# A change to a kernel

A Trainium2 kernel in Tile for eight cores. Each change is traced through the code before it is run; then its result is given, and at the end why.

## The inputs

From the reference program:

~~~python
kernel_name = 'mk_conv_preact_d2_conv_nchw64_956b12'
_drawn_inputs = setup_float32
def setup_float32(seed: int = 0):
    np.random.seed(seed)
    _w = jnp.asarray
    def _rec_inputs():
        import jax
        import jax.numpy as jnp
        _gk = jax.random.key(0)
        x = -7.109e-05 + 0.9999 * jax.random.normal(jax.random.fold_in(_gk, 1), (16, 64, 256, 256), jnp.float32)
        return x
    x = _rec_inputs()
    def _L0_conv_setup():
        import jax, jax.numpy as jnp
        import numpy as np
        N_HEADS = 4
        key = jax.random.key(0)
        k1, k2, k3 = jax.random.split(key, 3)
        x = jax.random.normal(k1, (16, 64, 256, 256), dtype=jnp.float32)
        weight_re = jax.random.normal(k2, (4, 16, 16, 32, 17), dtype=jnp.float32) * 0.01
        weight_im = jax.random.normal(k3, (4, 16, 16, 32, 17), dtype=jnp.float32) * 0.01
        bias = jnp.zeros((64, 1, 1), dtype=jnp.float32)
        return {'x': x, 'weight_re': weight_re, 'weight_im': weight_im, 'bias': bias}
    _L0_conv_all = _L0_conv_setup()
    _L0_conv_in = {k: v for k, v in _L0_conv_all.items() if k in ('weight_re', 'weight_im', 'bias', )}
    del _L0_conv_all
    def _L1_conv_setup():
        import jax, jax.numpy as jnp
        import numpy as np
        B, C, H, W = (64, 64, 64, 64)
        EPS = 1e-05
        key = jax.random.key(0)
        k1, k2 = jax.random.split(key)
        xs = 0.5 * jax.random.normal(k1, (B, C - 1, H, W), dtype=jnp.float32)
        x0 = jnp.sqrt(1.0 + jnp.sum(xs * xs, axis=1, keepdims=True))
        x = jnp.concatenate([x0, xs], axis=1)
        gamma = 0.5 + jax.random.uniform(k2, (C - 1,), dtype=jnp.float32)
        beta = 0.05 * jax.random.normal(jax.random.fold_in(key, 7), (C - 1,), dtype=jnp.float32)
        return {'x': x, 'gamma': gamma, 'beta': beta}
    _L1_conv_all = _L1_conv_setup()
    _L1_conv_in = {k: v for k, v in _L1_conv_all.items() if k in ('gamma', 'beta', )}
    del _L1_conv_all
    return {
        "x": x,
        "L0_conv_weight_re": _L0_conv_in["weight_re"],
        "L0_conv_weight_im": _L0_conv_in["weight_im"],
        "L0_conv_bias": _L0_conv_in["bias"],
        "L1_conv_gamma": _L1_conv_in["gamma"],
        "L1_conv_beta": _L1_conv_in["beta"],
    }
def setup_float32(seed=0):
    import zlib
    import numpy as np
    out = dict(_drawn_inputs(seed))
    spreads = {'L0_conv_bias': (0.0, 0.1)}
    factors = {'L0_conv_weight_re': 6.432, 'L0_conv_weight_im': 6.292, 'L1_conv_beta': 2.694}
    for name, (base, spread) in spreads.items():
        noise = np.random.default_rng([zlib.crc32(name.encode()), seed]).standard_normal(out[name].shape)
        drawn = base * np.exp(spread * noise) if base else spread * noise
        out[name] = jnp.asarray(drawn.astype(out[name].dtype))
    for name, factor in factors.items():
        out[name] = (out[name] * factor).astype(out[name].dtype)
    return out
def setup_inputs():
    return {k: jnp.asarray(v).astype(jnp.bfloat16) for k, v in setup_float32(0).items()}
~~~

## The kernel

This version passes the check below. Parts that the changes do not touch are left out, as marked.

~~~python
from contextlib import ExitStack
import numpy as np
import ml_dtypes
import concourse.replica_groups as rg
from concourse import bass, mybir
from concourse.kernels.custom_comms.operand import get_peer_info
from concourse.libnrt import PhysicalAddress
ALL = [list(range(8))]
HW = 65536.0
BF = ml_dtypes.bfloat16
def input_shard_spec():
    r8 = ("core_a", "core_b", "hbm")
    return {
        "x": (r8, None, None, None),
        "L0_conv_weight_re": (None, None, None, r8, None),
        "L0_conv_weight_im": (None, None, None, r8, None),
    }
def _consts():
    p = np.arange(128)
    ky = np.arange(17)
    w = np.arange(256)
    q = np.arange(32)
    kx = 4 * (q // 4) + 2 * (q % 2) + (q // 2) % 2
    F = np.zeros((128, 2, 2, 32))
# ... lines 25 to 28 left out
    G = np.zeros((128, 2, 2, 34))
# ... lines 30 to 45 left out
    M = np.zeros((34, 2, 256))
# ... lines 47 to 54 left out
    H = (c[:, None] == c[None, :]) * (half == 0)[:, None] / 16.0
# ... lines 56 to 77 left out
def kernel(tc, ins, outs):
    nc = tc.nc
    f32, bf = mybir.dt.float32, mybir.dt.bfloat16
    AF = mybir.ActivationFunctionType
    OP = mybir.AluOpType
    AX = mybir.AxisListType
    x, out = ins["x"], outs[0]
    wre, wim = ins["L0_conv_weight_re"], ins["L0_conv_weight_im"]
    bias, gamma, beta = ins["L0_conv_bias"], ins["L1_conv_gamma"], ins["L1_conv_beta"]
    pid = nc.sync.partition_id()
    act, tsc, stt = nc.scalar.activation, nc.vector.tensor_scalar, nc.vector.scalar_tensor_tensor
    tt, mm = nc.vector.tensor_tensor, nc.tensor.matmul
    fg_np, cb_np, mb_np, cf_np, tb_np = _consts()
    NCH = 16
    nc.scalar.preload_act_table_set("natural_log_exp_and_others")
    with ExitStack() as top, tc.sbuf_pool(name="keep", bufs=1) as keep, tc.sbuf_pool(name="xp", bufs=1) as xp:
        cb = keep.tile([128, 640], bf, name="cb")
        mb = keep.tile([34, 2, 256], bf, name="mb")
        idb = cb[:, 0:128]
        Ez = cb[:, 128:640].rearrange("p (i j m) -> p i j m", i=2, j=2)
        rows = keep.tile([128, 3, 128], f32, name="rows")
        brow = keep.tile([128, 64], f32, name="brow")
        ones = keep.tile([128, 128], f32, name="ones")
        dr = keep.tile([128, 8, 3], f32, name="dr")
        kk_ = keep.tile([128, 2], f32, name="kk_")
        ksc = keep.tile([128, 1], f32, name="ksc")
        xt = [[xp.tile([128, 4, 512], bf, name=f"x{b}_{k}") for k in range(NCH)] for b in range(2)]
        def ximg(b, c):
            return xt[b][c // 4][:, c % 4, :]
        def pix(ap):
            return ap.rearrange("c (p j) w -> p c (j w)", j=2)
        with tc.sbuf_pool(name="mid", bufs=1) as mid:
            wpool = ExitStack()
            wp = wpool.enter_context(tc.sbuf_pool(name="wp", bufs=1, side="right"))
            fg = wp.tile([128, 264], bf, name="fg")
            F = fg[:, 0:128].rearrange("p (j k) -> p j k", j=2)
            G = fg[:, 128:264].rearrange("p (a h k) -> p a h k", a=2, h=2)
            Ws = [wp.tile([128, 16, 68], bf, name=f"Ws{i}") for i in range(2)]
            Wb = [wp.tile([128, 34, 8, 16], bf, name=f"W{i}") for i in range(2)]
            cf = mid.tile([128, 656], f32, name="cf")
            idf, P2, P2a, H, Sg = (cf[:, 128 * i : 128 * i + 128] for i in range(5))
            sgn, bm, hm = cf[:, 640:641], cf[:, 641:643], cf[:, 648:656]
            biasT = mid.tile([128, 1], f32, name="biasT")
            gamT = mid.tile([128, 1], f32, name="gamT")
            betT = mid.tile([128, 1], f32, name="betT")
            onesb = mid.tile([128, 128], bf, name="onesb")
            bbN = mid.tile([1, 64], f32, name="bbN")
            tab = mid.tile([128, 188], bf, name="tab")
            eps = mid.tile([128, 1], f32, name="eps")
            ssq = mid.tile([128, 64], f32, name="ssq")
            Xs = mid.tile([128, 8, 152], bf, name="Xs")
            Xr = mid.tile([128, 8, 152], bf, name="Xr")
            DZ = mid.tile([128, 16, 512], bf, name="DZ")
            nc.vector.memset(ones[:], 1.0)
            nc.vector.memset(eps[:], 1e-5)
            nc.vector.memset(gamT[:], 1.0)
            nc.vector.memset(betT[:], 0.0)
            nc.vector.memset(onesb[:], 1.0)
            nc.vector.memset(brow[:], 0.0)
            RING = 9
            ring = [DZ[:, 2 * j : 2 * j + 2, :] for j in range(8)]
            def mkD(u, eng):
                src = xt[u // 16][u % 16][:].rearrange("p (c e) w -> p c e w", e=2)
                dst = ring[u % RING]
                for cs, op in ((((0, 1), OP.add), ((1, 2), OP.subtract)) if u % 16 == 0 else (((0, 2), OP.subtract),)):
                    cs = slice(*cs)
                    eng.tensor_tensor(out=dst[:, cs, :], in0=src[:, cs, 0, :], in1=src[:, cs, 1, :], op=op)
            with tc.sbuf_pool(name="pa", bufs=1) as pa, tc.psum_pool(name="psA", bufs=1) as psA:
                Zt = [
                    DZ[:].rearrange("p a b -> p (a b)").rearrange("p (h k c) -> p h k c", h=2, k=64),
                    pa.tile([128, 2, 64, 64], bf, name="Zt1")[:],
                ]
                scr = [pa.tile([128, 1024], bf, name=f"scr{i}") for i in range(2)]
                Xps = psA.tile([128, 4, 512], f32, name="Xps")
                cfb = pa.tile([128, 656], bf, name="cfb")
# ... lines 153 to 195 left out
                sx = mid.tile([128, 2, 4], f32, name="sx")
                m1 = mid.tile([128, 2, 4], f32, name="m1")
                r1 = mid.tile([128, 2], f32, name="r1")
                dc = mid.tile([128, 2], f32, name="dc")
                ssd = mid.tile([128, 2, 32], f32, name="ssd")
                for b in range(2):
                    for g in range(16):
                        last = b == 1 and g == 15
                        z = psA.tile([128, 4, 2, 64], f32, name="z", bufs=3)
                        if last:
                            z2 = psA.tile([128, 4, 2, 64], f32, name="z", bufs=3)
# ... lines 207 to 225 left out
                        else:
                            nc.vector.tensor_copy(out=dst, in_=src)
                        for e in range(2):
                            pr = b * 32 + 2 * g + e
                            pc = xt[b][g][:, 2 * e : 2 * e + 2, :].rearrange("p c w -> p (c w)")
                            if e == 0 or (b == 1 and g in (6, 12)):
                                act(out=scr[e][:], in_=pc, func=AF.Square, accum_out=ssq[:, pr : pr + 1])
                            else:
                                stt(
                                    out=scr[1][:], in0=pc, scalar=1.0, in1=pc, op0=OP.mult, op1=OP.mult,
                                    accum_out=ssq[:, pr : pr + 1],
                                )
                    st = psA.tile([128, 36], f32, name="st")
                    sxb, m1b, r1b = sx[:, b, :], m1[:, b, :], r1[:, b : b + 1]
                    def stage2(o, kk, cols):
                        for t in range(4):
                            part, hf = t // 2, t % 2
                            lhs = Zt[b][:, hf, part * 32 + 2 * kk : part * 32 + 2 * kk + 2, :]
                            mm(o, lhsT=lhs, rhs=G[:, part, hf, cols], start=t == 0, stop=t == 3)
                    stage2(st[:, 2:3], 0, slice(0, 1))
                    nc.vector.tensor_copy(out=sxb[:, 0:1], in_=st[:, 2:3])
                    for kk in range(16):
                        stage2(Xps[:, 2 * b + kk // 8, (kk % 8) * 34 : (kk % 8) * 34 + 34], kk, slice(0, 34))
                        if kk == 4:
                            mm(st[:, 0:1], lhsT=P2a, rhs=sxb[:, 0:1], start=True, stop=True)
                            tsc(out=m1b[:, 0:1], in0=st[:, 0:1], scalar1=0.5 / HW, scalar2=None, op0=OP.mult)
                            tt(out=m1b[:, 1:2], in0=m1b[:, 0:1], in1=m1b[:, 0:1], op=OP.mult)
                        if kk == 7:
                            mm(st[:, 4:36], lhsT=ones[:], rhs=ssq[:, 32 * b : 32 * b + 32], start=True, stop=True)
                            stt(
                                out=ssd[:, b, :], in0=st[:, 4:36], scalar=1.0, in1=P2[:, 0:64].rearrange("p (n e) -> p n e", e=2)[:, :, 0],
                                op0=OP.mult, op1=OP.mult, accum_out=sxb[:, 1:2],
                            )
                            stt(
                                out=m1b[:, 2:3], in0=sxb[:, 1:2], scalar=0.5 / HW, in1=m1b[:, 1:2], op0=OP.mult,
                                op1=OP.subtract,
                            )
                            act(out=m1b[:, 1:2], in_=m1b[:, 2:3], func=AF.Ln, bias=eps[:])
                            act(out=r1b, in_=m1b[:, 1:2], func=AF.Exp, scale=-0.5)
                            act(out=m1b[:, 3:4], in_=m1b[:, 1:2], func=AF.Exp, scale=0.5)
                    for h in range(2):
                        xo = Xs[:, 4 * h : 4 * h + 4, 68 * b : 68 * b + 68]
                        xi = Xps[:, 2 * b + h, 0:272].rearrange("p (s f) -> p s f", s=4)
                        if h == 0:
                            act(out=xo, in_=xi, func=AF.Copy, scale=r1b)
                        else:
                            tsc(out=xo, in0=xi, scalar1=r1b, scalar2=None, op0=OP.mult)
                    stt(out=dc[:, b : b + 1], in0=m1b[:, 0:1], scalar=-HW, in1=sxb[:, 0:1], op0=OP.mult, op1=OP.add)
                    tsc(out=sxb[:, 2:3], in0=m1b[:, 3:4], scalar1=2.0, scalar2=None, op0=OP.mult)
                    tsc(out=sxb[:, 3:4], in0=m1b[:, 0:1], scalar1=2.0, scalar2=None, op0=OP.mult)
                    tt(out=Xs[0:64, 0, 68 * b : 68 * b + 1], in0=dc[0:64, b : b + 1], in1=r1[0:64, b : b + 1], op=OP.mult)
                    nc.vector.tensor_copy(out=Xs[:, :, 136 + 8 * b : 144 + 8 * b].bitcast(f32), in_=sxb.unsqueeze(1).to_broadcast([128, 8, 4]))
            for u in (0, 1, 2, 5, 6):
                mkD(u, nc.gpsimd)
            nc.gpsimd.tensor_tensor(out=bbN[:], in0=bbN[:], in1=brow[0:1, :], op=OP.add)
            nc.gpsimd.tensor_scalar(out=bbN[:], in0=bbN[:], scalar1=HW, scalar2=None, op0=OP.mult)
            with tc.collective(replica_groups=ALL, shared_outs=[Xr[:]], sems=1) as cc:
                inc = cc.remote_dma_broadcast_einops(Xr[:].bitcast(f32), Xs[:].bitcast(f32), remote_sem=cc.sems[0], rearrange="R p S f -> S p R f")
                cc.wait_inc(cc.sems[0], inc, acquire=[Xr[:]])
            E_ = mybir.EngineType
            with tc.sbuf_pool(name="pb", bufs=1, reuse_waits="tile") as pb, tc.manual_schedule(engines={E_.Pool}):
# ... lines 287 to 291 left out
                Xq = pbx.tile([128, 8, 4, 2, 17], bf, name="Xq")
                tsc(out=Xq[:, :, :, 0, :], in0=xv[:, :, :, 1, :], scalar1=-1.0, scalar2=None, op0=OP.mult)
                act(out=Xq[:, :, :, 1, :], in_=xv[:, :, :, 0, :], func=AF.Copy)
                Ys = pb.tile([128, 8, 2, 68], bf, name="Ys")
                Yr = pb.tile([128, 8, 2, 68], bf, name="Yr")
                wq = pbx.tile([128, 8, 2, 68], bf, name="wq")
                def modes(t, i):
                    return t[:, 68 * i : 68 * i + 68].unsqueeze(1).unsqueeze(1).to_broadcast([128, 8, 2, 68])
                def flat16(ap):
                    return ap.rearrange("p r b f -> p (r b) f")
                sxr, e2r, ir1, m1r = (
                    Xr[:, :, 136:152].bitcast(f32).rearrange("p r (b i) -> p r b i", b=2)[:, :, :, i] for i in range(4)
                )
                for kh in range(2):
                    cs = slice(34 * kh, 34 * kh + 34)
                    tt(
                        out=wq[:, :, :, cs], in0=xd[:, :, :, cs],
                        in1=tab[:, cs].unsqueeze(1).unsqueeze(1).to_broadcast([128, 8, 2, 34]), op=OP.mult,
                    )
                    nc.gpsimd.tensor_tensor(
                        out=wq[:, :, :, cs], in0=wq[:, :, :, cs], in1=ir1.unsqueeze(3).to_broadcast([128, 8, 2, 34]), op=OP.mult
                    )
                bt = pb.tile([128, 4], f32, name="bt")
                base = pb.tile([128, 2, 8, 2], f32, name="base")
                c2 = pb.tile([128, 8, 2], f32, name="c2")
                e2e = pb.tile([128, 8, 2], f32, name="e2e")
                tsc(out=bt[:, 0:1], in0=biasT[:], scalar1=HW, scalar2=bm[:, 0:1], op0=OP.mult, op1=OP.mult)
                tt(out=bt[:, 1:2], in0=bt[:, 0:1], in1=biasT[:], op=OP.mult)
                tsc(out=bt[:, 3:4], in0=biasT[:], scalar1=2.0, scalar2=None, op0=OP.mult)
                tt(out=bt[:, 2:3], in0=bt[:, 3:4], in1=bm[:, 0:1], op=OP.mult)
                tsc(out=base[:, 0], in0=sxr, scalar1=bm[:, 0:1], scalar2=bt[:, 0:1], op0=OP.mult, op1=OP.add)
                tsc(out=base[:, 1], in0=sxr, scalar1=bt[:, 2:3], scalar2=bt[:, 1:2], op0=OP.mult, op1=OP.add)
                tsc(out=c2[:], in0=m1r, scalar1=bt[:, 3:4], scalar2=None, op0=OP.add)
                tsc(out=e2e[:], in0=e2r, scalar1=0.5 / HW, scalar2=None, op0=OP.mult)
                Wl = [w_[:].rearrange("p m g o -> p m (g o)") for w_ in Wb]
                sa = pb.tile([128, 2, 16], f32, name="sa")
                sr = pb.tile([128, 8, 2, 16], f32, name="sr")
                tA = pbx.tile([128, 16, 68], bf, name="tA")
                sk = pb.tile([128, 2, 16], f32, name="sk")
                with tc.psum_pool(name="psB", bufs=1, reuse_waits="tile") as psB:
                    ye = [psB.tile([128, 32], f32, name=f"ye{kh}") for kh in range(2)]
                    for kh in range(2):
                        yp = psB.tile([128, 16, 32], f32, name=f"yp{kh}")
# ... lines 335 to 344 left out
                        act(out=yd[:, :, :, 0:16], in_=ysrc, func=AF.Copy)
                        nc.vector.tensor_copy(out=yd[:, :, :, 16], in_=ye[kh][:].rearrange("p (g a) -> p g a", a=2))
                        cs = slice(34 * kh, 34 * kh + 34)
                        tAk, Yk = tA[:, :, cs], flat16(Ys[:])[:, :, cs]
                        tt(
                            out=tAk, in0=Yk, in1=tab[:, 68 + 34 * kh : 102 + 34 * kh].unsqueeze(1).to_broadcast([128, 16, 34]),
                            op=OP.mult,
# ... lines 352 to 374 left out
                YT = k2.tile([34, 2, 32, 64], bf, name="YT")
                w_sb = k2.tile([128, 2, 512], f32, name="w_sb")
                ck_sb = k2.tile([128, 2, 512], bf, name="ck_sb")
                pcs = ExitStack()
                pc = pcs.enter_context(tc.sbuf_pool(name="pc", bufs=1, side="right", reuse_waits="tile"))
                ring.append(pc.tile([128, 2, 512], bf, name="D8")[:])
                Tp = [k2.tile([128, 512], bf, name=f"Tp{i}") for i in range(2)]
                cst = pb.tile([128, 8], f32, name="cst")
                arow = pb.tile([128, 128], f32, name="arow")
                arb = pb.tile([128, 128], bf, name="arb")
                VT = pb.tile([34, 2, 32], bf, name="VT")
                S = pb.tile([128, 2, 16], f32, name="S")
                S12 = pb.tile([128, 2, 16], f32, name="S12")
                t1 = pb.tile([128, 16], f32, name="t1")
                t2_ = pb.tile([128, 16], f32, name="t2_")
                t3 = pb.tile([128, 16], f32, name="t3")
                junk = pb.tile([128, 16], f32, name="junk")
                mg = pb.tile([128, 16], f32, name="mg")
                r2 = pb.tile([128, 16], f32, name="r2")
                v = pb.tile([128, 16], f32, name="v")
# ... lines 395 to 397 left out
                vals = pb.tile([128, 4], f32, name="vals")
                dgb = pb.tile([128, 128], bf, name="dgb")
                dg = pc.tile([128, 3, 128], f32, name="dg")
                ab = pb.tile([128, 4], f32, name="ab")
                am = pb.tile([128, 2, 2], bf, name="am")
                acc = pc.tile([128, 2, 512], f32, name="acc")
                ut = pc.tile([128, 2, 512], f32, name="ut")
                tm = pb.tile([128, 2, 512], f32, name="tm")
                d2 = pb.tile([128, 4], f32, name="d2")
                E_ = mybir.EngineType
# ... lines 408 to 410 left out
                ):
                    sm = psC.tile([128, 128], f32, name="sm")
                    sp, mp, mq = sm[:, 0:32].rearrange("p (a b) -> p a b", a=2), sm[:, 32:36], sm[:, 36:40]
                    rp = psC.tile([128, 4, 128], f32, name="rp")
                    al_ = [psC.tile([128, 512], f32, name=f"al{b}") for b in range(2)]
                    al1 = [al_[1][:, 0:256], rp[:, 0:2, :].rearrange("p a b -> p (a b)")]
                    va = sm[0:34, 64:128].rearrange("p (b s h) -> p b s h", b=2, s=16)
                    def synth(pool, spool, lhs, nm, bufs=2, vb=2):
                        vp = pool.tile([128, 256], f32, name=nm, bufs=bufs)
                        for i in range(2):
                            for part in range(2):
                                o = i * 64 + part * 32
                                mm(vp[o : o + 32, :], lhsT=lhs(i), rhs=mb[:, part, :], start=True, stop=True)
                        vs = spool.tile([128, 256], bf, name="vs", bufs=vb)
                        act(out=vs[:], in_=vp[:], func=AF.Copy)
                        return vs
                    def addE(dst, vs, i, start, stop):
                        for j in range(2):
                            d_ = dst[j] if isinstance(dst, list) else dst[:, 256 * j : 256 * j + 256]
                            mm(d_, lhsT=Ez[:, i, j, :], rhs=vs[:], start=start, stop=stop and (j == 1 or isinstance(dst, list)))
                    def spread(g, eng):
                        b, q = g // 4, g % 4
                        yt = psC.tile([34, 4, 128], f32, name="yt", bufs=2)
                        for e in range(4):
                            s_, kh = 2 * q + e // 2, e % 2
                            mm(yt[:, e, :], lhsT=Yr[:, s_, b, 34 * kh : 34 * kh + 34], rhs=idb, start=True, stop=True)
                        if eng == "later":
                            return yt
                        spread_copy(g, yt)
                    def spread_copy(g, yt):
                        b, q = g // 4, g % 4
                        dst = YT[:, b, 8 * q : 8 * q + 8, :].rearrange("p k c -> p (k c)")
                        src = yt[:].rearrange("p e m -> p (e m)")
                        act(out=dst, in_=src, func=AF.Copy)
                    full = slice(0, 512)
                    halves = (slice(0, 256), slice(256, 512))
                    def diag_act(b, q):
                        da = pb.tile([128, 1, 128], bf, name="da", bufs=12)
                        act(out=da[:, 0, :], in_=idb, func=AF.Copy, scale=arow[:, 64 * b + 2 * q : 64 * b + 2 * q + 1])
                        return [(da, 0)]
                    def diag_dve(b, q):
                        da = pb.tile([128, 1, 128], bf, name="da", bufs=12)
                        tsc(out=da[:, 0, :], in0=idb, scalar1=rp[:, 3, 64 * b + 2 * q : 64 * b + 2 * q + 1], scalar2=None, op0=OP.mult)
                        return (da, 0)
                    def diag_pool(b, q, n):
                        da = pb.tile([128, 4, 128], bf, name="dp", bufs=5)
                        ar = arb[:, 64 * b + 2 * q : 64 * b + 2 * (q + n)].rearrange("p (q e) -> p q e", e=2)[:, :, 0:1]
                        nc.gpsimd.tensor_tensor(
                            out=da[:, 0:n, :], in0=idb.unsqueeze(1).to_broadcast([128, n, 128]),
                            in1=ar.to_broadcast([128, n, 128]), op=OP.mult,
                        )
                        return [(da, e) for e in range(n)]
                    def pe_alpha(b, q, dg_, hs=(0, 1)):
                        (da, e), rhs = dg_, ring[(16 * b + q // 2) % RING][:, q % 2, :]
                        if b == 0:
                            mm(al_[0][:], lhsT=da[:, e, :], rhs=rhs, start=q == 0, stop=False)
                            return
                        for h in hs:
                            mm(al1[h], lhsT=da[:, e, :], rhs=rhs[:, 256 * h : 256 * h + 256], start=q == 0, stop=False)
                    def warm(n, w=512):
                        for _ in range(n):
                            mm(al_[1][:, 0:w], lhsT=idb, rhs=ximg(0, 0)[:, 0:w], start=True, stop=True)
                    def head(b, src, h):
                        act(out=tm[:, b, h], in_=src, func=AF.Relu, scale=rmm, bias=cst[:, b : b + 1])
                        stt(out=ut[:, b, h], in0=tm[:, b, h], scalar=2.0 + 2e-5, in1=tm[:, b, h], op0=OP.add, op1=OP.mult)
                    def a_root(b, h):
                        act(out=ut[:, b, h], in_=ut[:, b, h], func=AF.Ln, bias=cst[:, 5:6])
                        act(out=acc[:, b, h], in_=ut[:, b, h], func=AF.Exp, scale=0.5)
                    def v_sum(b, h):
                        tt(out=acc[:, b, h], in0=tm[:, b, h], in1=acc[:, b, h], op=OP.add)
                    def a_dist(b, h):
                        act(out=acc[:, b, h], in_=acc[:, b, h], func=AF.Ln, bias=cst[:, 6:7])
                    def d_sq(b, h, i):
                        stt(
                            out=ck_sb[:, b, h], in0=acc[:, b, h], scalar=1.0, in1=acc[:, b, h], op0=OP.mult, op1=OP.mult,
                            accum_out=d2[:, i : i + 1],
                        )
                    def a_rinv(b, h):
                        act(out=ut[:, b, h], in_=ut[:, b, h], func=AF.Exp, scale=-0.5)
                    def p_coef(b):
                        nc.gpsimd.tensor_tensor(out=ck_sb[:, b, :], in0=acc[:, b, :], in1=ut[:, b, :], op=OP.mult)
                    def p_w(b):
                        g = nc.gpsimd
                        g.tensor_tensor(out=w_sb[:, b, :], in0=tm[:, b, :], in1=w_sb[:, b, :], op=OP.add)
                        g.tensor_scalar(
                            out=w_sb[:, b, :], in0=w_sb[:, b, :], scalar1=1.0 + 1e-5, scalar2=cst[:, 3:4], op0=OP.add, op1=OP.mult
                        )
                    def x00(b):
                        addE(x0p[b], vs["x"], b, False, True)
                        act(
                            out=w_sb[:, b, :], in_=x0p[b][:], func=AF.Identity,
                            scale=rows[:, 0, 64 * b : 64 * b + 1], bias=rows[:, 1, 64 * b : 64 * b + 1],
                        )
                    def step_bias():
                        nc.gpsimd.tensor_tensor(
                            out=YT[0:1, :, 0, :], in0=YT[0:1, :, 0, :], in1=bbN[:].unsqueeze(1).to_broadcast([1, 2, 64]),
                            op=OP.add,
                        )
                    for u in (4, 7, 8):
                        mkD(u, nc.gpsimd)
                    nc.gpsimd.memset(cst[:, 5:6], 2e-5 + 1e-10)
                    nc.gpsimd.memset(cst[:, 6:7], 1.0 + 1e-5)
                    for g in range(6):
                        spread(g, "a")
                        if g in (1, 2, 3):
                            warm(1, 256)
                    bs = base[:].rearrange("p a r b -> p a (r b)")
                    nc.vector.tensor_reduce(out=S[:], in_=sr[:].rearrange("p r a b -> p a b r"), axis=AX.X, op=OP.add)
                    tt(out=t1[:], in0=c2[:].rearrange("p r b -> p (r b)"), in1=S[:, 1, :], op=OP.mult)
                    tt(out=t2_[:], in0=bs[:, 1, :], in1=S[:, 0, :], op=OP.add)
                    tt(out=S12[:, 0, :], in0=bs[:, 0, :], in1=S[:, 1, :], op=OP.add)
                    tt(out=S12[:, 1, :], in0=t2_[:], in1=t1[:], op=OP.add)
                    mm(sm[:, 0:32], lhsT=P2, rhs=S12[:].rearrange("p a b -> p (a b)"), start=True, stop=True)
                    yts = [spread(g, "later") for g in (6, 7)]
                    x0p = [psX.tile([128, 512], f32, name="xq", bufs=2) for b in range(2)]
                    for b in range(2):
                        mm(x0p[b][:], lhsT=idb, rhs=ximg(b, 0), start=True, stop=False)
                    warm(1)
                    tsc(out=mg[:], in0=sp[:, 0, :], scalar1=0.5 / HW, scalar2=None, op0=OP.mult)
                    tt(out=t2_[:], in0=mg[:], in1=mg[:], op=OP.mult)
                    stt(out=t3[:], in0=sp[:, 1, :], scalar=0.5 / HW, in1=t2_[:], op0=OP.mult, op1=OP.subtract)
                    tt(out=t3[:], in0=t3[:], in1=e2e[:].rearrange("p r b -> p (r b)"), op=OP.add)
                    act(out=t3[:], in_=t3[:], func=AF.Ln, bias=eps[:])
                    act(out=r2[:], in_=t3[:], func=AF.Exp, scale=-0.5)
                    stt(out=t1[:], in0=S12[:, 0, :], scalar=1.0 / HW, in1=mg[:], op0=OP.mult, op1=OP.subtract)
                    selh, sel0, sel1 = (tab[:, 137 + 16 * i : 153 + 16 * i] for i in range(3))
                    stt(out=junk[:], in0=mg[:], scalar=1.0, in1=selh, op0=OP.mult, op1=OP.mult, accum_out=nmg)
                    tt(out=mgo, in0=biasT[:], in1=nmg, op=OP.subtract)
                    stt(out=junk[:], in0=t1[:], scalar=1.0, in1=r2[:], op0=OP.mult, op1=OP.mult, accum_out=v[:, 0:1])
                    mm(mp[:, 0:1], lhsT=H, rhs=v[:, 0:1], start=True, stop=True)
                    for g in (6, 7):
                        spread_copy(g, yts[g - 6])
                    warm(1)
                    stt(out=junk[:], in0=r2[:], scalar=1.0, in1=selh, op0=OP.mult, op1=OP.mult, accum_out=r2o)
                    tt(out=sr2, in0=r2o, in1=sgn, op=OP.mult)
                    stt(out=junk[:], in0=r2[:], scalar=1.0, in1=sel0, op0=OP.mult, op1=OP.mult, accum_out=ro[:, 0:1])
                    tt(out=vals[:, 0:1], in0=sr2, in1=mp[:, 0:1], op=OP.mult)
                    tsc(out=dgb[:], in0=idb, scalar1=vals[:, 0:1], scalar2=None, op0=OP.mult)
                    mm(rp[:, 3, :], lhsT=onesb[:], rhs=dgb[:], start=True, stop=True)
                    warm(1)
                    nc.vector.tensor_copy(out=v[:, 0:1], in_=mp[:, 0:1])
                    tt(out=v[:, 1:2], in0=v[:, 0:1], in1=v[:, 0:1], op=OP.mult)
                    mm(mq[:, 1:2], lhsT=Sg, rhs=v[:, 1:2], start=True, stop=True)
                    act(out=arb[:], in_=rp[:, 3, :], func=AF.Copy)
                    dl = [diag_dve(0, q) for q in range(2)]
                    nc.vector.tensor_copy(out=arow[:], in_=rp[:, 3, :])
                    dl += [diag_act(0, q)[0] for q in range(2, 4)] + diag_pool(0, 4, 4)
                    tsc(out=v[:, 2:3], in0=mq[:, 1:2], scalar1=1e-5, scalar2=None, op0=OP.max)
                    dls = [dl]
                    act(out=v[:, 2:3], in_=v[:, 2:3], func=AF.Ln)
                    act(out=rmm, in_=v[:, 2:3], func=AF.Exp, scale=-0.5)
                    for q in range(8):
                        pe_alpha(0, q, dl[q])
                    tt(out=mus, in0=v[:, 0:1], in1=sgn, op=OP.mult)
                    stt(out=junk[:], in0=r2[:], scalar=1.0, in1=sel1, op0=OP.mult, op1=OP.mult, accum_out=ro[:, 1:2])
                    for b in range(2):
                        tsc(out=am[:, b, :], in0=bm, scalar1=mus, scalar2=ro[:, b : b + 1], op0=OP.mult, op1=OP.mult)
                    tt(out=ab[:, 0:1], in0=vals[:, 0:1], in1=mgo, op=OP.mult)
                    tsc(out=ab[:, 2:4], in0=bm, scalar1=ab[:, 0:1], scalar2=None, op0=OP.mult)
                    tt(out=mu, in0=v[:, 0:1], in1=rmm, op=OP.mult)
                    tt(out=vals[:, 1:2], in0=gamT[:], in1=r2o, op=OP.mult)
                    tt(out=nmg, in0=nmg, in1=betT[:], op=OP.add)
                    stt(out=vals[:, 2:3], in0=vals[:, 1:2], scalar=-1.0, in1=nmg, op0=OP.mult, op1=OP.mult)
                    stt(out=vals[:, 3:4], in0=gamT[:], scalar=-1.0, in1=mu, op0=OP.mult, op1=OP.mult)
                    for i in range(3):
                        tsc(out=dg[:, i, :], in0=idf, scalar1=vals[:, i + 1 : i + 2], scalar2=None, op0=OP.mult)
                    for u in range(9, 13):
                        mkD(u, nc.vector)
                    def diags(G):
                        b, q = G // 4, 8 * (G % 4)
                        if G in (5,):
                            return diag_pool(b, q, 4) + diag_pool(b, q + 4, 4)
                        return diag_pool(b, q, 4) + [diag_act(b, q + j)[0] for j in range(4, 8)]
                    def step_rows():
                        mm(mq[:, 2:4], lhsT=ones[:], rhs=ab[:, 2:4], start=True, stop=True)
                        mm(
                            rp[:, 0:3, :].rearrange("p a b -> p (a b)"), lhsT=ones[:],
                            rhs=dg[:].rearrange("p a b -> p (a b)"), start=True, stop=True,
                        )
                        act(out=rows[:], in_=rp[:, 0:3, :], func=AF.Copy)
                    def step_va():
                        for b_ in range(2):
                            for s_ in range(8):
                                for kh in range(2):
                                    mm(
                                        va[:, b_, 2 * s_ + kh, :], lhsT=Yr[:, s_, b_, 34 * kh : 34 * kh + 34],
                                        rhs=am[:, b_, :], start=True, stop=True,
                                    )
                        nc.vector.tensor_copy(out=VT[:], in_=va.rearrange("p b s h -> p b (s h)"))
                    def step_cst():
                        for b_ in range(2):
                            tsc(out=cst[:, b_ : b_ + 1], in0=mq[:, 2 + b_ : 3 + b_], scalar1=rmm, scalar2=-1.0 - 1e-5, op0=OP.mult, op1=OP.add)
                        tsc(out=cst[:, 2:3], in0=rows[:, 2, 0:1], scalar1=-1.0, scalar2=1.0, op0=OP.mult, op1=OP.add)
                        nc.vector.reciprocal(out=cst[:, 3:4], in_=cst[:, 2:3])
                    def x1_xq(b, c, i, vs_, pool, bufs):
                        xq = pool.tile([128, 512], f32, name="xq", bufs=bufs)
                        mm(xq[:], lhsT=idb, rhs=ximg(b, c), start=True, stop=False)
                        addE(xq, vs_, i, False, True)
                        return xq
                    def x1_T0(b, c, xq, T):
                        bc = 64 * b + c
                        act(out=T[:], in_=xq[:], func=AF.Identity, scale=rows[:, 0, bc : bc + 1], bias=rows[:, 1, bc : bc + 1])
                    def T_w(b, c, T):
                        bc = 64 * b + c
                        stt(out=T[:], in0=w_sb[:, b, :], scalar=rows[:, 2, bc : bc + 1], in1=T[:], op0=OP.mult, op1=OP.add)
                    def T_c(b, T):
                        tt(out=T[:], in0=T[:], in1=ck_sb[:, b, :], op=OP.mult)
                    def T_mid(b, c, T):
                        T_w(b, c, T)
                        T_c(b, T)
                    vs = {}
                    steps = {
                        5: [step_rows, step_bias],
                        7: [step_va],
                        9: [step_cst],
                        11: [lambda: vs.update(a=synth(psC, pb, lambda i: VT[:, i, :], "yt", vb=3))],
                        12: [
                            lambda: vs.update(x=synth(psC, pb, lambda i: YT[:, i, :, 0], "yt", vb=3)),
                            lambda: vs.update(p=synth(psC, pb, lambda i: YT[:, 0, :, 4 + i], "yt", vb=3)),
                        ],
                        14: [lambda: x00(0), lambda: x00(1)],
                        15: [lambda: addE(al_[0], vs["a"], 0, False, True)],
                        16: [lambda: head(0, al_[0][:], full), lambda: a_root(0, full)],
                        18: [lambda: a_rinv(0, full)],
                        23: [lambda: v_sum(0, full), lambda: a_dist(0, full)],
                        24: [lambda: p_w(0)],
                        25: [lambda: d_sq(0, full, 0), lambda: p_coef(0)],
                    }
                    for G in range(8):
                        for g in {0: (1,), 1: (2,), 2: (3,), 3: (4,), 4: (5, 6, 7)}.get(G, ()):
                            dls.append(diags(g))
                        for j in range(4):
# ... lines 643 to 646 left out
                            if u >= 4 and RING <= u + RING < 32:
                                mkD(u + RING, nc.gpsimd if u + RING in (14, 22, 28) else nc.vector)
                            for f_ in steps.get(u, []):
                                f_()
# ... lines 651 to 658 left out
                    h0, h1 = halves
                    head(1, al1[0], h0)
                    a_root(1, h0)
                    v_sum(1, h0)
                    head(1, al1[1], h1)
                    p_w(1)
                    a_dist(1, h0)
                    a_root(1, h1)
                    d_sq(1, h0, 1)
                    v_sum(1, h1)
                    a_dist(1, h1)
                    d_sq(1, h1, 2)
                    with tc.collective(replica_groups=ALL, shared_outs=[dr[:]], sems=1) as cc:
                        inc = cc.remote_dma_broadcast_einops(
                            dr[:], d2[:, 0:3], remote_sem=cc.sems[0], repeat="R p f -> S p R f"
                        )
                        cc.wait_inc(cc.sems[0], inc, acquire=[dr[:]])
                    x1_T0(0, 4, pre[0], Tp[0])
                    T_mid(0, 4, Tp[0])
                    a_rinv(1, full)
                    p_coef(1)
                    x1_T0(0, 5, pre[1], Tp[1])
                pcs.close()
        with tc.sbuf_pool(name="pd", bufs=1, reuse_waits="tile") as pd, tc.psum_pool(
            name="psD", bufs=1, reuse_waits="tile"
        ) as psD:
            NR = 4
            slots = [[pd.tile([128, 2, 512], bf, name=f"sl{q}_{r}") for r in range(1, 8)] for q in range(NR)]
            order = list(range(4, 64)) + [1, 2, 3, 0]
            live = {}
            def d_front(b, h):
                c, i = order[h], h % 2
                if i == 0:
                    live["vs"] = synth(psD, pd, lambda ii: YT[:, b, :, order[h + ii]], "vp")
                T = None
                if c:
                    T = Tp[h % 4] if h % 4 < 2 else pd.tile([128, 512], bf, name="T", bufs=2)
                xq = x1_xq(b, c, i, live["vs"], *((psX, 2) if h % 4 < 2 else (psD, 2)))
                if c:
                    x1_T0(b, c, xq, T)
                    T_mid(b, c, T)
                return xq, T
            def d_back(b, h, ac, xq, T):
                c = order[h]
                xi = ximg(b, c)
                if c:
                    stt(out=xi, in0=T[:], scalar=ksc[:], in1=xq[:], op0=OP.mult, op1=OP.add)
                    act(out=T[:], in_=T[:], func=AF.Square, scale=ksc[:], bias=brow[:, c : c + 1])
                    mm(ac[:], lhsT=idb, rhs=T[:], start=h == 0, stop=h == 62)
                else:
                    t = w_sb[:, b, :]
                    act(out=t, in_=ac[:], func=AF.Ln, bias=1.0)
                    act(out=t, in_=t, func=AF.Exp, scale=0.5)
                    tt(out=xi, in0=t, in1=xq[:], op=OP.add)
            acs = [psD.tile([128, 512], f32, name="ac", bufs=2) for b in range(2)]
            E_ = mybir.EngineType
            NPRE = 2
            with tc.manual_schedule(engines={E_.PE, E_.DVE, E_.Activation}):
                mm(acs[1][:, 0:24], lhsT=ones[:], rhs=dr[:].rearrange("p r a -> p (r a)"), start=True, stop=True)
                nc.vector.tensor_reduce(out=kk_[:, 0:1], in_=acs[1][:, 0:24], axis=AX.X, op=OP.add)
                T_w(0, 5, Tp[1])
                act(out=kk_[:, 1:2], in_=kk_[:, 0:1], func=AF.Ln, scale=1.0 / (16.0 * HW))
                act(out=kk_[:, 0:1], in_=kk_[:, 1:2], func=AF.Exp, scale=0.5)
                tsc(out=kk_[:, 0:1], in0=kk_[:, 0:1], scalar1=1e-5, scalar2=None, op0=OP.add)
                nc.vector.reciprocal(out=ksc[:], in_=kk_[:, 0:1])
                d_back(0, 0, acs[0], pre[0], Tp[0])
                T_c(0, Tp[1])
                d_back(0, 1, acs[0], pre[1], Tp[1])
            for b in range(2):
                for h in range(NPRE if b == 0 else 0, 64):
                    d_back(b, h, acs[b], *d_front(b, h))
            rounds = []
            for b in range(2):
                for k in list(range(1, 16)) + [0]:
                    if b == 0 and k == 1:
                        rounds += [(b, k, 0, 1), (b, k, 1, 1), (b, k, 2, 2)]
                    else:
                        rounds += [(b, k, 0, 2), (b, k, 2, 2)]
            def store(src, gb, k, s0, ns):
                nc.sync.dma_start(out=pix(out[gb, 4 * k + s0 : 4 * k + s0 + ns]), in_=src)
# ... lines 739 to 747 left out
                    def pa_of(q):
                        return PhysicalAddress.from_phys(rg.logical_to_physical_core_id(base + q))
# ... lines 750 to 777 left out
~~~

## The check

Each version is built for the chip and then run in the instruction-level simulator with its race detector on. The run must end, and the outputs must be finite and agree with the reference within bounds. A version can fail by a data race, a semaphore race, a deadlock, NaN or inf, wrong values, a read of memory that it has not written, or a refusal by the build. The simulator fills memory that was never written with NaN and refuses most reads of bytes that still belong to an earlier tile. Tile gives a tile its slot at its first write; tiles of one tag take their slots in the order in which the code first writes them, while other ready work may be reordered; a deadlock over slots is found when the kernel is built. The race detector takes semaphore waits and drains, with what follows from them, as order. Queue order serves between TensorE's matmuls and transposes, except in the row-tile case below; on another engine it does not order a compute instruction's write after an earlier compute instruction's read, whatever the distance. It also counts as data races, when nothing orders them, two engines on one PSUM bank and 32-partition quadrant, reads included; two matmuls from different row tiles of one tiling mode into one bank and quadrant; and two Pool instructions in which different Q7 cores both read or both write the same 16 partitions, the cores being counted from each operand's start partition. A wait on an engine's compute instruction covers its earlier compute instructions. Most reads of SBUF or PSUM bytes last written under another tensor's name are refused, padding included.

## Change 1, to the kernel above

~~~diff
--- before.py
+++ after.py
@@ -99,7 +99,10 @@
         brow = keep.tile([128, 64], f32, name="brow")
         ones = keep.tile([128, 128], f32, name="ones")
         dr = keep.tile([128, 8, 3], f32, name="dr")
-        kk_ = keep.tile([128, 2], f32, name="kk_")
+        ex = keep.tile([128, 2], f32, name="ex")
+        nc.vector.memset(ex[:, 0:1], -0.5)
+        nc.vector.memset(ex[:, 1:2], 0.5)
+        kk_ = keep.tile([128, 26], f32, name="kk_")
         ksc = keep.tile([128, 1], f32, name="ksc")
         xt = [[xp.tile([128, 4, 512], bf, name=f"x{b}_{k}") for k in range(NCH)] for b in range(2)]
         def ximg(b, c):
@@ -136,6 +139,8 @@
             nc.vector.memset(brow[:], 0.0)
             RING = 9
             ring = [DZ[:, 2 * j : 2 * j + 2, :] for j in range(8)]
+            def power(o, i, e):
+                nc.gpsimd.tensor_tensor(out=o, in0=i, in1=ex[:, e : e + 1].to_broadcast(list(i.shape)), op=OP.pow)
             def mkD(u, eng):
                 src = xt[u // 16][u % 16][:].rearrange("p (c e) w -> p c e w", e=2)
                 dst = ring[u % RING]
@@ -249,7 +254,7 @@
                         if kk == 4:
                             mm(st[:, 0:1], lhsT=P2a, rhs=sxb[:, 0:1], start=True, stop=True)
                             tsc(out=m1b[:, 0:1], in0=st[:, 0:1], scalar1=0.5 / HW, scalar2=None, op0=OP.mult)
-                            tt(out=m1b[:, 1:2], in0=m1b[:, 0:1], in1=m1b[:, 0:1], op=OP.mult)
+                            tsc(out=m1b[:, 1:2], in0=m1b[:, 0:1], scalar1=m1b[:, 0:1], scalar2=1e-5, op0=OP.mult, op1=OP.subtract)
                         if kk == 7:
                             mm(st[:, 4:36], lhsT=ones[:], rhs=ssq[:, 32 * b : 32 * b + 32], start=True, stop=True)
                             stt(
@@ -260,7 +265,7 @@
                                 out=m1b[:, 2:3], in0=sxb[:, 1:2], scalar=0.5 / HW, in1=m1b[:, 1:2], op0=OP.mult,
                                 op1=OP.subtract,
                             )
-                            act(out=m1b[:, 1:2], in_=m1b[:, 2:3], func=AF.Ln, bias=eps[:])
+                            act(out=m1b[:, 1:2], in_=m1b[:, 2:3], func=AF.Ln)
                             act(out=r1b, in_=m1b[:, 1:2], func=AF.Exp, scale=-0.5)
                             act(out=m1b[:, 3:4], in_=m1b[:, 1:2], func=AF.Exp, scale=0.5)
                     for h in range(2):
@@ -322,7 +327,7 @@
                 tsc(out=base[:, 0], in0=sxr, scalar1=bm[:, 0:1], scalar2=bt[:, 0:1], op0=OP.mult, op1=OP.add)
                 tsc(out=base[:, 1], in0=sxr, scalar1=bt[:, 2:3], scalar2=bt[:, 1:2], op0=OP.mult, op1=OP.add)
                 tsc(out=c2[:], in0=m1r, scalar1=bt[:, 3:4], scalar2=None, op0=OP.add)
-                tsc(out=e2e[:], in0=e2r, scalar1=0.5 / HW, scalar2=None, op0=OP.mult)
+                tsc(out=e2e[:], in0=e2r, scalar1=0.5 / HW, scalar2=1e-5, op0=OP.mult, op1=OP.add)
                 Wl = [w_[:].rearrange("p m g o -> p m (g o)") for w_ in Wb]
                 sa = pb.tile([128, 2, 16], f32, name="sa")
                 sr = pb.tile([128, 8, 2, 16], f32, name="sr")
@@ -472,6 +477,9 @@
                             mm(al_[1][:, 0:w], lhsT=idb, rhs=ximg(0, 0)[:, 0:w], start=True, stop=True)
                     def head(b, src, h):
                         act(out=tm[:, b, h], in_=src, func=AF.Relu, scale=rmm, bias=cst[:, b : b + 1])
+                        if b:
+                            head_u(b, h)
+                    def head_u(b, h):
                         stt(out=ut[:, b, h], in0=tm[:, b, h], scalar=2.0 + 2e-5, in1=tm[:, b, h], op0=OP.add, op1=OP.mult)
                     def a_root(b, h):
                         act(out=ut[:, b, h], in_=ut[:, b, h], func=AF.Ln, bias=cst[:, 5:6])
@@ -506,8 +514,7 @@
                             out=YT[0:1, :, 0, :], in0=YT[0:1, :, 0, :], in1=bbN[:].unsqueeze(1).to_broadcast([1, 2, 64]),
                             op=OP.add,
                         )
-                    for u in (4, 7, 8):
-                        mkD(u, nc.gpsimd)
+                    mkD(4, nc.gpsimd)
                     nc.gpsimd.memset(cst[:, 5:6], 2e-5 + 1e-10)
                     nc.gpsimd.memset(cst[:, 6:7], 1.0 + 1e-5)
                     for g in range(6):
@@ -526,12 +533,14 @@
                     for b in range(2):
                         mm(x0p[b][:], lhsT=idb, rhs=ximg(b, 0), start=True, stop=False)
                     warm(1)
+                    mkD(7, nc.vector)
                     tsc(out=mg[:], in0=sp[:, 0, :], scalar1=0.5 / HW, scalar2=None, op0=OP.mult)
                     tt(out=t2_[:], in0=mg[:], in1=mg[:], op=OP.mult)
                     stt(out=t3[:], in0=sp[:, 1, :], scalar=0.5 / HW, in1=t2_[:], op0=OP.mult, op1=OP.subtract)
                     tt(out=t3[:], in0=t3[:], in1=e2e[:].rearrange("p r b -> p (r b)"), op=OP.add)
-                    act(out=t3[:], in_=t3[:], func=AF.Ln, bias=eps[:])
+                    act(out=t3[:], in_=t3[:], func=AF.Ln)
                     act(out=r2[:], in_=t3[:], func=AF.Exp, scale=-0.5)
+                    mkD(8, nc.gpsimd)
                     stt(out=t1[:], in0=S12[:, 0, :], scalar=1.0 / HW, in1=mg[:], op0=OP.mult, op1=OP.subtract)
                     selh, sel0, sel1 = (tab[:, 137 + 16 * i : 153 + 16 * i] for i in range(3))
                     stt(out=junk[:], in0=mg[:], scalar=1.0, in1=selh, op0=OP.mult, op1=OP.mult, accum_out=nmg)
@@ -630,8 +639,8 @@
                         ],
                         14: [lambda: x00(0), lambda: x00(1)],
                         15: [lambda: addE(al_[0], vs["a"], 0, False, True)],
-                        16: [lambda: head(0, al_[0][:], full), lambda: a_root(0, full)],
-                        18: [lambda: a_rinv(0, full)],
+                        16: [lambda: head(0, al_[0][:], full)],
+                        18: [lambda: head_u(0, full), lambda: a_root(0, full), lambda: a_rinv(0, full)],
                         23: [lambda: v_sum(0, full), lambda: a_dist(0, full)],
                         24: [lambda: p_w(0)],
                         25: [lambda: d_sq(0, full, 0), lambda: p_coef(0)],
@@ -664,6 +673,7 @@
                     p_w(1)
                     a_dist(1, h0)
                     a_root(1, h1)
+                    a_rinv(1, full)
                     d_sq(1, h0, 1)
                     v_sum(1, h1)
                     a_dist(1, h1)
@@ -674,9 +684,8 @@
                         )
                         cc.wait_inc(cc.sems[0], inc, acquire=[dr[:]])
                     x1_T0(0, 4, pre[0], Tp[0])
+                    p_coef(1)
                     T_mid(0, 4, Tp[0])
-                    a_rinv(1, full)
-                    p_coef(1)
                     x1_T0(0, 5, pre[1], Tp[1])
                 pcs.close()
         with tc.sbuf_pool(name="pd", bufs=1, reuse_waits="tile") as pd, tc.psum_pool(
@@ -715,12 +724,14 @@
             NPRE = 2
             with tc.manual_schedule(engines={E_.PE, E_.DVE, E_.Activation}):
                 mm(acs[1][:, 0:24], lhsT=ones[:], rhs=dr[:].rearrange("p r a -> p (r a)"), start=True, stop=True)
-                nc.vector.tensor_reduce(out=kk_[:, 0:1], in_=acs[1][:, 0:24], axis=AX.X, op=OP.add)
+                stt(
+                    out=kk_[:, 2:26], in0=acs[1][:, 0:24], scalar=1.0 / (16.0 * HW), in1=ones[:, 0:24], op0=OP.mult, op1=OP.mult,
+                    accum_out=kk_[:, 0:1],
+                )
                 T_w(0, 5, Tp[1])
-                act(out=kk_[:, 1:2], in_=kk_[:, 0:1], func=AF.Ln, scale=1.0 / (16.0 * HW))
-                act(out=kk_[:, 0:1], in_=kk_[:, 1:2], func=AF.Exp, scale=0.5)
-                tsc(out=kk_[:, 0:1], in0=kk_[:, 0:1], scalar1=1e-5, scalar2=None, op0=OP.add)
-                nc.vector.reciprocal(out=ksc[:], in_=kk_[:, 0:1])
+                power(kk_[:, 1:2], kk_[:, 0:1], 1)
+                tsc(out=kk_[:, 1:2], in0=kk_[:, 1:2], scalar1=1e-5, scalar2=None, op0=OP.add)
+                nc.vector.reciprocal(out=ksc[:], in_=kk_[:, 1:2])
                 d_back(0, 0, acs[0], pre[0], Tp[0])
                 T_c(0, Tp[1])
                 d_back(0, 1, acs[0], pre[1], Tp[1])
~~~

### Trace

1. The hunks, in order.
 - (a) `keep`: new `ex` [128,2] f32 with two vector memsets; `kk_` grows to [128,26].
 - (b) new `power` helper: a Pool `tensor_tensor` with `OP.pow`.
 - (c) `m1b[:, 1:2]` becomes mean² − 1e-5, and its `Ln` drops `bias=eps[:]`.
 - (d) `e2e` gains `+ 1e-5`, and the `Ln` of `t3` drops its bias.
 - (e) `head` no longer forms `ut` for b = 0; `head_u` does so at step 18.
 - (f) `mkD(7)` goes to DVE and later; `mkD(8)` stays on Pool but later.
 - (g) `a_rinv(1, full)` moves up, and `p_coef(1)` moves ahead of `T_mid(0, 4)`.
 - (h) the final scale uses an accumulating `stt` and `power` in place of reduce, Ln and Exp.

2. Hunk (c). Formerly var = S·0.5/HW − m², then Ln(var + 1e-5). Now column 1 = m·m − 1e-5, and column 2 = S·0.5/HW − (m² − 1e-5) = var + 1e-5. The Ln then has its default bias, as in the existing `act(out=v[:, 2:3], in_=v[:, 2:3], func=AF.Ln)`. Does anything later read column 1 or 2 with the old meaning? Column 1 is overwritten by the Ln, and the exported values use columns 0 and 3 only. The `tsc` pairs a pointer scalar (one f32 per partition) with an fp32 immediate, and both forms are scalar operands in the Trainium skill's page "VectorE: DVE Perf Modes". Algebra and operands agree.

3. Hunk (d). `t3` = variance part + `e2e`, and `e2e` = e2r·0.5/HW + 1e-5. The printed consumer of `e2e` is only the `tt` into `t3`, so the Ln argument is the same sum. Is the tiny term lost in fp32? It is added to a quantity of order one, where the ulp is about 1e-7. The effect is far below the data's bf16 rounding.

4. Hunk (f). RING = 9, so u = 7 uses `ring[7]` = DZ rows 14 to 15 and u = 8 uses `ring[8]`, the `D8` tile. Who reads them first? `pe_alpha(0, q)` for q = 0..7 reads u = q//2 = 0..3. Reads of u = 7 and 8 belong to the later loop, after both writes in code order. `ring.append(...)` precedes both. The next writes of those slots are mkD(16) and mkD(17), issued in the loop from u ≥ 7, and Tile orders them behind the readers.
 Could Pool block in a cycle? Pool's manual order becomes mkD(4), two cst memsets, mkD(8), then `diag_pool(0,4,4)`. mkD(8) needs only `xt` and the D8 slot; that slot sits where the closed right-hand pools were, whose users are earlier. DVE's mkD(7) needs `xt` and DZ, whose old readers are the stage-2 matmuls. No reverse edge arises.
 mkD(7) is one subtraction on two bf16 SBUF inputs, both at partition 0, so the quadrant hang clause of that page is not met.

5. Hunk (e), b = 0. At u = 16, `tm` = Relu(al_[0]). At u = 18, DVE writes `ut` from `tm`; Activation then does Ln into `ut`, Exp into `acc`, and the reciprocal-root Exp into `ut`. At u = 23, `v_sum` reads `tm` and `acc`; at 25, `p_coef` reads `ut`. Is `ut` read before 18? No printed step does so. Does `a_rinv` destroy the log before `a_root`'s Exp reads it? The lambdas run in list order, and Tile guards that write after read. For b = 1, `head` calls `head_u(b, h)` itself, with h0 and h1 as before.

6. Hunk (g). The Activation sequence for b = 1 is now a_root h0, a_dist h0, a_root h1, a_rinv full, a_dist h1. `a_rinv` needs the Ln of both halves, and both a_root calls precede it. Does a_dist h1 need the old `ut`? It reads `acc` only.
 `p_coef(1)` writes `ck_sb[:, 1]`, which `d_sq` uses as a scratch output. Both d_sq calls still precede it in code, so the write-after-write order and final contents hold. `T_mid(0, 4)` reads `ck_sb[:, 0]`, a different range. Pool's order relative to the collective is the same.

7. Hunk (h). The matmul leaves 24 columns in `acs[1]`. `stt` writes `kk_[:, 2:26]`, 24 columns, with `ones[:, 0:24]` as multiplier, and accumulates Σ/(16·HW) into `kk_[:, 0:1]`. Shapes match; one input is PSUM and the other SBUF, within the one-PSUM-input rule of the Trainium skill's page "PSUM — Partial Sum Buffer".
 `power` then computes kk0^0.5 into column 1. Exponent index 1 holds 0.5, correct, while index 0 (−0.5) is unused. Adding 1e-5 and taking the reciprocal gives the old `ksc`. The base is a mean of squares, positive, so no NaN arises.

8. Is `power` legal on Pool? Its operands are SBUF f32 and not PSUM, which matters since Pool cannot reach PSUM. Both start at partition 0, so each Q7 core serves its own 16 partitions. The Trainium skill does not say whether a Pool `pow` is accepted, so a build refusal remains a residual doubt.
 Ordering: DVE stt → Pool → DVE tsc on tracked `kk_`. Pool is outside that manual schedule, and its input depends on no later DVE instruction, so DVE's wait closes. `ex` is memset at the start under its own name in `keep`, before the read.

9. Space, rounding to 32 bytes per partition.
 - `keep` is now 1280+1024+1536+256+512+96+32+128+32 = 4896, up 128. `xt` is 131072.
 - Middle phase: `mid` printed 25536; YT, w_sb, ck_sb and Tp 16384; `pc` 11776; `pb` printed 21760. The total is 211424 against about 208 KiB.
 - Last phase: 4896+131072+16384 plus slots 4·7·2048 = 57344, T 2048 and vs 1024, giving 212768. That leaves very little, 128 bytes less than was spare before.
 Lines 395-397 and 739-777 are not printed, and the skill's 208 KiB is approximate, so tightness is a real but unproven risk. The printed sum fits.

10. Weighing. No race, wrong value or cycle appeared. The riskiest new access is Pool's read of `kk_[:, 0:1]` and DVE's read back, closed by Tile's tracked dependences around `power(kk_[:, 1:2], kk_[:, 0:1], 1)`. What could still go wrong is a build refusal, over `pow` or over the few spare bytes. The forecast is a pass.

Verdict before the run: it passes the check (chance of passing: 82 in 100).

### Result

The version passed the check.

## Why change 1 passed

A near version was refused by the build:

~~~text
AssertionError: tensor_scalar on nc.gpsimd: op0=add and op1=pow must each be one of bypass, add, subtract, mult, max, min, is_equal, is_gt, is_ge, is_le, is_lt, the Pool engine's TENSOR_SCALAR op set (neuron-cc: NCC_IXCG966 "Instruction engine check failed (Pool)"; a bit-vector op pair is a Vector-engine-only form there, NCC_IBIR766). not_equal and the bit-vector ops run on nc.vector.tensor_scalar; divide, pow, mod and abs_max on neither engine's tensor_scalar
~~~

From that version to this one (the hunks that bear on the fault; 4 others are left out):

~~~diff
--- before.py
+++ after.py
@@ -100,5 +100,8 @@
         ones = keep.tile([128, 128], f32, name="ones")
         dr = keep.tile([128, 8, 3], f32, name="dr")
-        kk_ = keep.tile([128, 2], f32, name="kk_")
+        ex = keep.tile([128, 2], f32, name="ex")
+        nc.vector.memset(ex[:, 0:1], -0.5)
+        nc.vector.memset(ex[:, 1:2], 0.5)
+        kk_ = keep.tile([128, 26], f32, name="kk_")
         ksc = keep.tile([128, 1], f32, name="ksc")
         xt = [[xp.tile([128, 4, 512], bf, name=f"x{b}_{k}") for k in range(NCH)] for b in range(2)]
@@ -137,6 +140,6 @@
             RING = 9
             ring = [DZ[:, 2 * j : 2 * j + 2, :] for j in range(8)]
-            def power(o, i, add, e):
-                nc.gpsimd.tensor_scalar(out=o, in0=i, scalar1=add, scalar2=e, op0=OP.add, op1=OP.pow)
+            def power(o, i, e):
+                nc.gpsimd.tensor_tensor(out=o, in0=i, in1=ex[:, e : e + 1].to_broadcast(list(i.shape)), op=OP.pow)
             def mkD(u, eng):
                 src = xt[u // 16][u % 16][:].rearrange("p (c e) w -> p c e w", e=2)
@@ -263,6 +266,7 @@
                                 op1=OP.subtract,
                             )
-                            power(r1b, m1b[:, 2:3], 1e-5, -0.5)
-                            power(m1b[:, 3:4], m1b[:, 2:3], 1e-5, 0.5)
+                            act(out=m1b[:, 1:2], in_=m1b[:, 2:3], func=AF.Ln)
+                            act(out=r1b, in_=m1b[:, 1:2], func=AF.Exp, scale=-0.5)
+                            act(out=m1b[:, 3:4], in_=m1b[:, 1:2], func=AF.Exp, scale=0.5)
                     for h in range(2):
                         xo = Xs[:, 4 * h : 4 * h + 4, 68 * b : 68 * b + 68]
@@ -535,5 +539,6 @@
                     stt(out=t3[:], in0=sp[:, 1, :], scalar=0.5 / HW, in1=t2_[:], op0=OP.mult, op1=OP.subtract)
                     tt(out=t3[:], in0=t3[:], in1=e2e[:].rearrange("p r b -> p (r b)"), op=OP.add)
-                    power(r2[:], t3[:], 1e-5, -0.5)
+                    act(out=t3[:], in_=t3[:], func=AF.Ln)
+                    act(out=r2[:], in_=t3[:], func=AF.Exp, scale=-0.5)
                     mkD(8, nc.gpsimd)
                     stt(out=t1[:], in0=S12[:, 0, :], scalar=1.0 / HW, in1=mg[:], op0=OP.mult, op1=OP.subtract)
@@ -562,5 +567,6 @@
                     tsc(out=v[:, 2:3], in0=mq[:, 1:2], scalar1=1e-5, scalar2=None, op0=OP.max)
                     dls = [dl]
-                    power(rmm, v[:, 2:3], 0.0, -0.5)
+                    act(out=v[:, 2:3], in_=v[:, 2:3], func=AF.Ln)
+                    act(out=rmm, in_=v[:, 2:3], func=AF.Exp, scale=-0.5)
                     for q in range(8):
                         pe_alpha(0, q, dl[q])
@@ -719,10 +725,12 @@
             with tc.manual_schedule(engines={E_.PE, E_.DVE, E_.Activation}):
                 mm(acs[1][:, 0:24], lhsT=ones[:], rhs=dr[:].rearrange("p r a -> p (r a)"), start=True, stop=True)
-                nc.vector.tensor_reduce(out=kk_[:, 0:1], in_=acs[1][:, 0:24], axis=AX.X, op=OP.add)
+                stt(
+                    out=kk_[:, 2:26], in0=acs[1][:, 0:24], scalar=1.0 / (16.0 * HW), in1=ones[:, 0:24], op0=OP.mult, op1=OP.mult,
+                    accum_out=kk_[:, 0:1],
+                )
                 T_w(0, 5, Tp[1])
-                nc.gpsimd.tensor_scalar(
-                    out=kk_[:, 1:2], in0=kk_[:, 0:1], scalar1=1.0 / (16.0 * HW), scalar2=0.5, op0=OP.mult, op1=OP.pow
-                )
-                power(ksc[:], kk_[:, 1:2], 1e-5, -1.0)
+                power(kk_[:, 1:2], kk_[:, 0:1], 1)
+                tsc(out=kk_[:, 1:2], in0=kk_[:, 1:2], scalar1=1e-5, scalar2=None, op0=OP.add)
+                nc.vector.reciprocal(out=ksc[:], in_=kk_[:, 1:2])
                 d_back(0, 0, acs[0], pre[0], Tp[0])
                 T_c(0, Tp[1])
~~~

The easiest break was the form of the Pool power. The near version's helper was `nc.gpsimd.tensor_scalar(out=o, in0=i, scalar1=add, scalar2=e, op0=OP.add, op1=OP.pow)`. The message refuses exactly that pair, op0=add and op1=pow, because both ops must belong to the Pool TENSOR_SCALAR set and pow is not in it. Pow, it adds, is on neither engine's tensor_scalar. The rule comes from the message.

The call that raised it is likely the first in code order, `power(r1b, m1b[:, 2:3], 1e-5, -0.5)`. The near version's direct call with `op0=OP.mult, op1=OP.pow` falls under the same rule, but the build stopped before judging it (not run).

This version keeps one power, as `nc.gpsimd.tensor_tensor(..., op=OP.pow)`, with its exponent from `ex`, memset to 0.5 in column 1. It stands where the near version had its direct call. Four of the helper's five printed uses (`r1b`, `m1b[:, 3:4]`, `r2` and `rmm`) went back to Ln and Exp on Activation, and the fifth, for `ksc`, became an add and a reciprocal on DVE. That the build takes a Pool tensor_tensor with pow is shown by the pass.

The value holds too. The `stt` scales by 1/(16·HW) and accumulates into `kk_[:, 0:1]`, `power` takes its root, and DVE adds 1e-5 and takes the reciprocal. Tile's tracked dependences on `kk_` order DVE, Pool, DVE.

On a chip. No chip run of this version is shown, and a pass in the simulator leaves that open.

The trace in hindsight. Step 7 settled the values and step 8 the ordering. Step 8 also asked the right question, whether a Pool `pow` is accepted, and left it open, so the deciding point was forecast and not closed; the pass closes it for tensor_tensor.

Step 9's sums recount: 4896, 211424 and 212768. The build's acceptance settles the space doubt for lines 395 to 397 and 739 to 777. Step 4's remark that D8 sits "where the closed right-hand pools were" rested partly on left-out lines.

To carry over. When arithmetic moves to Pool, check each op against the op set of the exact instruction form: here pow was refused in tensor_scalar and accepted in tensor_tensor.
